# A change to a kernel

A Trainium2 kernel in raw Bass. Each change is traced through the code before it is run; then its result is given, and at the end why.

## The inputs

The reference program's inputs, by name, type and shape:

~~~text
x: float32 [8, 1024, 512]
condB_zX: float32 [8]
condB_zY: float32 [8]
condB_zR: float32 [8]
itok_B_0_2: int32 [8]
itok_B_0_7: int32 [8]
itok_B_0_6: int32 [8]
L1_cond_W1: float32 [512, 128]
L1_cond_b1: float32 [128]
L1_cond_v: float32 [128]
L2_cond_weight: float32 [8, 512, 512]
L2_cond_bias: float32 [8, 512]
L3_cond_down_w: float32 [8, 512, 128]
L3_cond_down_b: float32 [8, 128]
L3_cond_up_w: float32 [8, 128, 512]
L3_cond_up_b: float32 [8, 512]
L3_cond_ln_g: float32 [8, 512]
L3_cond_ln_b: float32 [8, 512]
~~~

## The kernel

This version passes the check below. Parts that the changes do not touch are left out, as marked.

~~~python
from contextlib import ExitStack
import numpy as np
import concourse.bass as bass
from concourse import mybir
F32 = mybir.dt.float32
F32R = mybir.dt.float32r
I32 = mybir.dt.int32
ALU = mybir.AluOpType
ACT = mybir.ActivationFunctionType
AX = mybir.AxisListType
P = 128
BIG = -1.0e30
EPS = 1e-5
TABLE = 4
Z_X, Z_Y, CENTRE, MINUS_R = range(TABLE)
def wait_past(eng, sem, count):
    if isinstance(count, int) and count <= 0:
        return
    eng.wait_ge(sem, count)
class Chain:
    def __init__(self, sem, per_batch):
        self.sem, self.per_batch, self.n = sem, per_batch, 0
# ... lines 23 to 30 left out
def build(nc, x, condB_zX, condB_zY, condB_zR, itok_B_0_2, itok_B_0_7, itok_B_0_6,
          L1_W1, L1_b1, L1_v, L2_w, L2_b, L3_dw, L3_db, L3_uw, L3_ub, L3_g, L3_b, out):
    B, S, D = x.shape
    A = L1_W1.shape[1]
    NJ = S // P
    KD = D // P
# ... lines 37 to 44 left out
    with ExitStack() as ctx:
        def sb(name, shape, dt=F32):
            return ctx.enter_context(nc.sbuf_tensor(name, shape, dt))
        def ps(name, cols):
            return ctx.enter_context(nc.psum_tensor(name, [P, cols], F32))
        def sem(name):
            return ctx.enter_context(nc.semaphore(name))
        ident = sb("ident", [P, P])
        masks = sb("masks", [P, 3, MASK])
        ones = sb("ones", [P, P])
# ... lines 55 to 71 left out
        x2f = sb("x2f", [P, 2, S])
        x1, x1t, x2h, x2l = [], [], [], []
        for q in range(2):
# ... lines 75 to 79 left out
            x2h.append(sb(f"x2h{q}", [P, KD, S], F32R))
        wn_wd = sb("wn_wd", [P, KD + 1, D])
        wn = wn_wd[:, 0:KD, :]
        wd = wn_wd[:, KD, :].rearrange("p (k a) -> p k a", a=P)
# ... lines 84 to 86 left out
        vh = sb("vh", [P, KD, P], F32R)
        vl = sb("vl", [P, KD, P], F32R)
        wu = sb("wu", [P, D])
        wuh = sb("wuh", [P, 2, D], F32R)
        wul = sb("wul", [P, 2, D], F32R)
# ... lines 92 to 97 stand in the diff
        up_row = sb("up_row", [P, D])
        zf = x2f[:, 0, :]
# ... lines 100 to 119 left out
        front_ps = ctx.enter_context(nc.psum_tensor("front_ps", [P, NF, 512], F32))
        pair_a = front_ps[:, 0:2, :].rearrange("p b n -> p (b n)")
        pair_b = front_ps[:, 2:4, :].rearrange("p b n -> p (b n)")
        cbank = front_ps[:, 4, :]
        hidden_ps = (cbank, pair_a[:, 0:512])
        scalars = pair_a[:, 0:3 * B]
        row_ps = [ys[0][:, :], ys[1][:, :], ys[2][:, :], cbank] * 2
        W_PARTS = ((0, 1), (2,), (3,))
        w_ps = (pair_b, cbank, pair_a[:, 0:D])
        w0_ps = (ys[0], ys[1], ys[2], ys[0])
# ... lines 130 to 136 stand in the diff
        NG = len(GROUPS)
        off = [0]
# ... lines 139 to 168 left out
        ones_made = sem("ones_made")
        scalars_ps = sem("scalars_ps")
# ... lines 171 to 176 stand in the diff
        mask_loaded = sem("mask_loaded")
        up_loaded = sem("up_loaded")
# ... lines 179 to 191 left out
        sb_read = sem("sb_read")
# ... lines 193 to 206 left out
        x2h_ready = sem("x2h_ready")
        x2l_ready = sem("x2l_ready")
        wn_ready = sem("wn_ready")
        v_ps = sem("v_ps")
# ... lines 211 to 216 stand in the diff
        banks_cleared = sem("banks_cleared")
        wtl_ready = sem("wtl_ready")
# ... lines 219 to 252 left out
        def blk(j):
            return slice(j * P, (j + 1) * P)
# ... lines 255 to 265 left out
        def _(sp):
# ... lines 267 to 322 left out
            def load_linear(n):
                subject, profile, _ = tokens[n]
# ... lines 325 to 331 stand in the diff
                    "s (k p) -> p (s k)", p=P), allow_slow_non_contiguous=True).then_inc(wt_loaded, 16)
                wait_past(sp, bz_ready, n)
                sp.dma_start(bd_col[:, :], L3_db[bass.ds(profile, 1), :].rearrange("s p -> p s")
                             ).then_inc(wt_loaded, 16)
# ... lines 336 to 350 left out
            def opening():
# ... lines 352 to 359 left out
                load_linear(0)
# ... lines 361 to 368 left out
                load_scale(0)
# ... lines 370 to 379 stand in the diff
                load_next_tokens(2)
# ... lines 381 to 390 stand in the diff
                    load_next_tokens(m + 1)
# ... lines 392 to 395 left out
        def _(pool):
# ... lines 397 to 435 left out
            def add_below(m, c):
                r0, size = c * 2 * P, 2 * P
                pool.wait_ge(above_loaded[c], 16 * ABOVE_DMAS[c] * m)
                def add(dst, lo, hi):
# ... lines 440 to 444 left out
                    pool.dma_start(dst, src, accum_op=ALU.add).then_inc(below_added[c], 16)
# ... lines 446 to 452 left out
            def left_and_right(m, c):
                pool.wait_ge(halo, NC * m + c + 1)
                wait_past(pool, l0_done, NC * m + c - 1)
                pool.tensor_tensor(xd[:, c % 2, :, :], xn[:, c, :, 0:D], xn[:, c, :, 2:D + 2],
                                   ALU.add).then_inc(pool_a, 1)
            def start_sum(n):
                pool.wait_ge(row_loaded, 48 * n + 48)
                row = start_row[:, n % 2, :]
                pool.tensor_tensor(row, row, up_row[:, :], ALU.add).then_inc(start_ready, 1)
            def rest_difference(n):
                pool.wait_ge(row_loaded, 48 * n + 48)
                row = rest_row[:, n % 2, :]
                pool.tensor_tensor(row, row, up_row[:, :], ALU.subtract).then_inc(rest_ready, 1)
# ... lines 466 to 470 left out
            def finish(b, t):
                pool.wait_ge(scaled, NJ * b + t + 1)
                pool.wait_ge(base_stored[t % XB], 16 * (NJ // XB * b + t // XB) + 32)
                pool.dma_start(out[bass.ds(b, 1), blk(t), :].rearrange("b p d -> p (b d)"),
                               o_sb[:, t % OB, :], accum_op=ALU.add).then_inc(stored[t % OB], 16)
            def rest_up(n, q):
                pool.wait_ge(wuh_ready, n + 1)
                pool.tensor_tensor(wul[:, q, :], wu[:, :], wuh[:, q, :].bitcast(F32),
                                   ALU.subtract).then_inc(wul_ready, 1)
            def rest_x2(n, q, k):
                pool.wait_ge(x2h_ready, KD * n + k + 1)
                pool.wait_ge(x2s, NG * (KD * n + k + 1))
                pool.tensor_tensor(x2l[q][:, k, :], x2f[:, k % 2, :], x2h[q][:, k, :].bitcast(F32),
                                   ALU.subtract).then_inc(x2l_ready, 1)
# ... lines 485 to 487 left out
            def first():
# ... lines 489 to 492 left out
                left_and_right(1, 1)
# ... lines 494 to 505 stand in the diff
                if m is not None:
# ... lines 507 to 513 left out
                rest_up(n, q)
# ... lines 515 to 559 left out
        def _(pe):
            mm = pe.matmul
# ... lines 562 to 580 left out
            def fill(bank):
                pe.wait_ge(edges_clear, 1)
                mm(bank, filler[:, 0:P], filler, start=True, stop=True).then_inc(rows_filled, 1)
# ... lines 584 to 586 left out
            def spread_scalars():
                pe.wait_ge(scalars_in, 16 * SCALAR_DMAS)
                pe.wait_ge(ones_made, 1)
                mm(scalars, ones[0:1, :], raw3[0:1, :, :].rearrange("p q b -> p (q b)"), start=True, stop=True
                   ).then_inc(scalars_ps, 1)
            def sum_sides(t):
                pe.wait_ge(rows_seeded, t + 1)
                if t == 0:
                    pe.wait_ge(sides_made, 1)
                mm(row_ps[t], sides, xn[:, t // 2, t % 2, 1:D + 1], start=False, stop=False, skip_group_check=True)
            def sum_ends(t):
                if t == 0:
                    pe.wait_ge(ends_ready, 1)
                    pe.wait_ge(edges_split, 2)
                mm(row_ps[t], ends[:, t, :], edge_parts, start=False, stop=True, skip_group_check=True
                   ).then_inc(rows_summed, 1)
            def score_hidden(n, q, h):
# ... lines 604 to 610 left out
                for k in range(KD):
                    ins = mm(hidden_ps[h], w1[:, k, :], x1t[q][:, k, half(h)],
                             start=k == 0, stop=k == KD - 1)
                ins.then_inc(h_ps, 1)
            def spread_scores(n, h):
                pe.wait_ge(th_ready, 2 * n + h + 1)
                pe.wait_ge(x1t_ready, NC * n + 3)
                mm(pair_b[:, half(h)], v_col[:, 0:1].to_broadcast([P, P]), th[:, half(h)], start=True, stop=True
                   ).then_inc(sc_ps, 1)
            def scores_by_row(n):
                pe.wait_ge(th_ready, 2 * n + 2)
                for j in range(NJ):
                    ins = mm(SN[:, j:j + 1], th[:, blk(j)], v_col[:, :], start=True, stop=True)
# ... lines 624 to 638 stand in the diff
                pe.wait_ge(ex_ready, n + 1)
                mm(ZG, ones[:, :], E_ROW, start=True, stop=True).then_inc(g_ps, 1)
            def transpose_w(n, part):
                if part == 0:
                    pe.wait_ge(x2s, KD * NG * (n + 1))
                for hb in W_PARTS[part]:
                    if hb == 3:
                        pe.wait_ge(zf_ready, 4 * n + 4)
                    for ob in range(KD):
                        ins = pe.transpose(w_ps[part][:, (hb - W_PARTS[part][0]) * D + ob * P:
                                                      (hb - W_PARTS[part][0]) * D + (ob + 1) * P],
                                           wn[:, ob, blk(hb)], ident[:, :])
                ins.then_inc(wt_ps, 1)
            def transpose_first_w(hb):
                pe.wait_ge(wn_ready, 1)
                pe.wait_ge(rows_taken, NJ)
                if hb == 3:
                    pe.wait_ge(wtl_ready, 1)
                for ob in range(KD):
                    ins = pe.transpose(w0_ps[hb][:, blk(ob)], wn[:, ob, blk(hb)], ident[:, :])
                ins.then_inc(wt_ps, 1)
            def clear_banks():
                pe.wait_ge(wtl_ready, 4)
                for t in range(YB):
                    ins = mm(ys[t][:, :], ends[0:1, 3, :], zh[0:1, 0:D], start=True, stop=True)
# ... lines 664 to 677 stand in the diff
            def pool_blocks(n, q, k, groups):
                for g in groups:
# ... lines 680 to 689 left out
                    for j in range(j0, j1):
                        o = (j - j0) * (P + 1)
                        ins = mm(front_ps[:, GROUP_BANK[k % 2][g], o:o + P + 1], x1[q][:, k, j, :],
                                 pt[:, j, :], start=True, stop=True)
                if g == NG - 1:
                    ins.then_inc(p_mm, 1)
# ... lines 696 to 702 stand in the diff
                        ins = split_product(pair_a[:, half(h)], (
                            (vh[:, k, :], x2h[q][:, k, half(h)]), (vl[:, k, :], x2h[q][:, k, half(h)]),
                            (vh[:, k, :], x2l[q][:, k, half(h)])), k == 0, k == KD - 1)
                    if k == KD - 1:
                        ins.then_inc(z_ps, 1)
            def linear(b, q, t):
                y = bank(b, t)
                pe.wait_ge(y_seeded, NJ * b + t + 1)
                for k in range(KD):
                    if t == 0 and (k != 1 or b == 0):
                        pe.wait_ge(wtl_ready, w_parts(b) + ((1, 1, 2, 3) if b else (1, 2, 3, 4))[k])
                    ins = split_product(y[:, :], (
                        (x2h[q][:, k, blk(t)], wth[:, k, :]), (x2h[q][:, k, blk(t)], wtl[:, k, :]),
                        (x2l[q][:, k, blk(t)], wth[:, k, :])), False, k == KD - 1)
                ins.then_inc(y_ps, 1)
            def adapter_up(b, q, t):
# ... lines 719 to 724 left out
                ins = split_product(y[:, :], (
                    (zh[:, blk(t)], wuh[:, q, :]), (zh[:, blk(t)], wul[:, q, :]),
                    (zl[:, blk(t)], wuh[:, q, :])), False, True)
# ... lines 728 to 735 stand in the diff
                sum_sides(0)
                keep_warm()
                sum_sides(1)
# ... lines 739 to 752 stand in the diff
                sum_sides(7)
                sum_ends(7)
# ... lines 755 to 758 left out
                spread_scores(0, 0)
# ... lines 760 to 774 stand in the diff
                pool_blocks(0, 0, 1, (0, 1))
                pool_blocks(0, 0, 1, (2,))
# ... lines 777 to 784 stand in the diff
                transpose_x1(1, 1, 1)
                linear(0, 0, 1)
# ... lines 787 to 794 left out
                scores_by_row(1)
# ... lines 796 to 803 stand in the diff
                transpose_p(n, 1)
# ... lines 805 to 810 left out
                linear(b, 1 - q, 4)
# ... lines 812 to 814 left out
                linear(b, 1 - q, 5)
# ... lines 816 to 863 left out
        def _(act):
            def copy(dst, src):
                return act.activation(dst, src, ACT.Identity)
            def reflect(m, c):
                act.wait_ge(x_loaded[c], 16 * m + 16)
                copy(xn[:, c, :, 0:D + 2:D + 1], xn[:, c, :, 2:D:D - 3]).then_inc(halo, 1)
            def scale_rows(m, c):
                act.wait_ge(below_added[c], 16 * BELOW_DMAS[c] * m)
                act.activation(xu[:, c, :, :], xu[:, c, :, :], ACT.Identity,
                               scale=scalar(Z_Y, m)).then_inc(scaled_rows, 1)
# ... lines 874 to 882 left out
            def scale_edges():
# ... lines 884 to 886 left out
                act.activation(edges_y, edges, ACT.Identity, scale=zy).then_inc(edges_scaled, 1)
                act.activation(edge_parts[0:EDGE, :], edges, ACT.Identity, scale=zy).then_inc(edges_split, 1)
# ... lines 889 to 892 left out
            def seed_rows(c):
# ... lines 894 to 897 left out
                for j in range(2):
                    act.activation(row_ps[2 * c + j], xd[:, c % 2, j, :], ACT.Identity,
                                   scale=scalar(Z_X, 0)).then_inc(rows_seeded, 1)
            def centre(m, c):
                act.wait_ge(around, NC * (m - 1) + c + 1)
                act.activation(xd[:, c % 2, :, :], xn[:, c, :, 1:D + 1], ACT.Identity,
                               bias=scalar(CENTRE, m), scale=scalar(MINUS_R, m)
                               ).then_inc(c_done, 1)
# ... lines 906 to 911 left out
            def hidden(n, h):
                wait_past(act, p_mm, KD * n)
                act.wait_ge(h_ps, 2 * n + h + 1)
                act.activation(th[:, half(h)], hidden_ps[h], ACT.Tanh,
                               bias=b1_col[:, 0:1]).then_inc(th_ready, 1)
# ... lines 917 to 920 left out
            def row_exps(n):
                act.wait_ge(negm_ready, n + 1)
                for j in range(NJ):
                    ins = act.activation(pn[:, blk(j)], pn[:, blk(j)], ACT.Exp, bias=NEGM[:, j:j + 1],
                                         accum_out=ZD[:, j:j + 1])
                ins.then_inc(p_exp, 1)
# ... lines 927 to 933 stand in the diff
                act.wait_ge(wt_ps, w_parts(n) + part + 1)
                wait_past(act, y_ps, NJ * n)
                copy(wth[:, lo:hi, :], w_ps[part].rearrange("p (k q) -> p k q", k=hi - lo)
                     ).then_inc(wth_ready, 1)
            def round_first_w(hb):
                act.wait_ge(wt_ps, hb + 1)
                copy(wth[:, hb, :], w0_ps[hb][:, :]).then_inc(wth_ready, 1)
            def round_up(n, q):
                act.wait_ge(up_loaded, 16 * n + 16)
                wait_past(act, y_free, NJ * (n - 1))
                copy(wuh[:, q, :], wu[:, :]).then_inc(wuh_ready, 1)
# ... lines 945 to 950 left out
            def keep_alpha(n):
                act.wait_ge(al_ps, n + 1)
                wait_past(act, x2s, KD * NG * n)
                copy(alb[:, :], pair_b[:, :]).then_inc(alb_ready, 1)
            def round_x2(n, q, k):
                act.wait_ge(x2s, NG * (KD * n + k + 1))
                copy(x2h[q][:, k, :], x2f[:, k % 2, :]).then_inc(x2h_ready, 1)
            def adapter_relu(n, h):
                act.wait_ge(bz_ready, n + 1)
                act.wait_ge(z_ps, 2 * n + h + 1)
                wait_past(act, u_ps, NJ * n - NJ // 2 + h * (NJ // 2))
                act.activation(zf[:, half(h)], pair_a[:, half(h)], ACT.Relu,
                               bias=bz[:, 0:1]).then_inc(zf_ready, 1)
                act.activation(zh[:, half(h)], pair_a[:, half(h)], ACT.Relu,
                               bias=bz[:, 0:1]).then_inc(zf_ready, 1)
            def seed(b, t):
                act.wait_ge(start_ready, b + 1)
                if NJ * b + t < YB:
                    act.wait_ge(banks_cleared, 1)
                else:
                    act.wait_ge(y_free, NJ * b + t - YB + 1)
                copy(bank(b, t)[:, :], start_row[:, b % 2, :]).then_inc(y_seeded, 1)
            def scale(b, t):
                o = o_sb[:, t % OB, :]
                act.wait_ge(rstd_ready, NJ * b + t + 1)
                act.wait_ge(y_free, NJ * b + t + 1)
                act.activation(o, o, ACT.Identity, scale=rstd[:, t % OB:t % OB + 1]).then_inc(scaled, 1)
            def store_base(b, t):
                act.wait_ge(x3_ready, NJ * b + t + 1)
                act.dma_start(out[bass.ds(b, 1), blk(t), :].rearrange("b p d -> p (b d)"),
                              x3[:, t % XB, :]).then_inc(base_stored[t % XB], 16)
            def store_last(t):
                act.wait_ge(last_sum, t - FIRST_LAST + 1)
                act.dma_start(out[LAST:LAST + 1, blk(t), :].rearrange("b p d -> p (b d)"),
                              o_sb[:, t % OB, :]).then_inc(last_stored[t % OB], 16)
            def opening():
                load_scalars()
                load_edges()
                reflect(0, 0)
                square(0)
                square(1)
                seed_rows(0)
# ... lines 993 to 1001 stand in the diff
                keep_x1t(0, 0, 0)
# ... lines 1003 to 1005 left out
                hidden(0, 0)
                hidden(0, 1)
# ... lines 1008 to 1010 left out
                round_first_w(2)
# ... lines 1012 to 1054 stand in the diff
                small_exps(n)
                if m is not None:
                    reflect(m, 1)
                row_exps(n)
                round_v(n)
                keep_p(n, 0)
                store_base(b, 2)
                keep_alpha(n)
                keep_p(n, 1)
                seed(b, 4)
                scale(b, 1)
                if m is not None:
                    reflect(m, 2)
# ... lines 1068 to 1141 left out
        def _(dve):
# ... lines 1143 to 1146 left out
            def clear_tiles():
                dve.memset(filler, 0.0).then_inc(edges_clear, 1)
                dve.memset(edges, 0.0).then_inc(edges_clear, 1)
                dve.memset(ones[:, :], 1.0).then_inc(ones_made, 1)
                dve.memset(ends_f, 0.0).then_inc(edges_clear, 1)
                dve.wait_ge(strip_made, 1)
                dve.tensor_tensor(beside, strip[:, 0:P], strip[:, 2:P + 2],
                                  ALU.add).then_inc(beside_made, 1)
            def write_table():
# ... lines 1156 to 1164 left out
                centre = table[:, CENTRE, :]
# ... lines 1166 to 1168 left out
                dve.tensor_tensor(centre, centre, zr, ALU.add).then_inc(table_made, 1)
                dve.wait_ge(table_made, 1)
            def make_sides():
                dve.wait_ge(beside_made, 1)
                dve.tensor_scalar(beside, beside, scalar(Z_Y, 0), None, ALU.mult).then_inc(beside_made, 1)
                dve.wait_ge(beside_made, 2)
                dve.scalar_tensor_tensor(out=sides, in0=strip[:, 1:P + 1], scalar=scalar(CENTRE, 0),
                                         in1=beside, op0=ALU.mult, op1=ALU.add).then_inc(sides_made, 1)
            def make_ends():
                dve.wait_ge(ends_made, 1)
                dve.tensor_copy(ends, ends_f).then_inc(ends_ready, 1)
            def split_edges():
                dve.wait_ge(edges_scaled, 1)
                dve.wait_ge(edges_split, 1)
                dve.tensor_tensor(edge_parts[EDGE:2 * EDGE, :], edges_y, edge_parts[0:EDGE, :].bitcast(F32),
                                  ALU.subtract).then_inc(edges_split, 1)
            def add_sides(c):
                dve.wait_ge(halo, c + 1)
                wait_past(dve, rows_seeded, 2 * c - 2)
                dve.tensor_tensor(xd[:, c % 2, :, :], xn[:, c, :, 0:D], xn[:, c, :, 2:D + 2],
                                  ALU.add).then_inc(sides_added, 1)
            def add_around(m, c):
                dve.wait_ge(scaled_rows, NC * (m - 1) + c + 1)
                dve.wait_ge(pool_a, NC * (m - 1) + c + 1)
                dve.scalar_tensor_tensor(out=xu[:, c, :, :], in0=xd[:, c % 2, :, :], scalar=scalar(Z_X, m),
                                         in1=xu[:, c, :, :], op0=ALU.mult, op1=ALU.add
                                         ).then_inc(around, 1)
# ... lines 1196 to 1206 left out
            def times_x(m, c):
                dve.wait_ge(c_done, NC * (m - 1) + c + 1)
                dve.tensor_tensor(xd[:, c % 2, :, :], xd[:, c % 2, :, :], xn[:, c, :, 1:D + 1],
                                  ALU.mult).then_inc(own_done, 1)
            def diffuse(m, q, c):
                dve.wait_ge(own_done, NC * (m - 1) + c + 1)
                wait_past(dve, y_ps, NJ * (m - 2) + 2 * c + 2)
                dve.tensor_tensor(x1[q][:, :, 2 * c:2 * c + 2, :].rearrange("p k j i -> p j k i"),
                                  xd[:, c % 2, :, :].rearrange("p j (k i) -> p j k i", i=P),
                                  xu[:, c, :, :].rearrange("p j (k i) -> p j k i", i=P),
                                  ALU.add).then_inc(l0_done, 1)
# ... lines 1218 to 1226 stand in the diff
                wait_past(dve, pt_ps, 2 * n)
                spread = pair_b[:, half(h)].rearrange("p (j l) -> p j l", l=P)
# ... lines 1229 to 1232 left out
                front.mark(dve.tensor_tensor(pn[:, half(h)].rearrange("p (j l) -> p j l", l=P),
                                             spread, own_mask, ALU.add))
                dve.tensor_reduce(MI[:, 4 * h:4 * h + 4], spread, AX.X, ALU.max).then_inc(sb_read, 1)
            def maxima(n):
# ... lines 1237 to 1239 left out
                dve.wait_ge(sb_read, 2 * n + 2)
                mi_all = MI.rearrange("p (o i) -> p o i", o=1).to_broadcast([P, NJ, NJ])
                front.mark(dve.tensor_tensor(by_j(KM), by_j(mask[:, P:P + NB]), mi_all, ALU.add))
# ... lines 1243 to 1245 left out
                front.mark(dve.tensor_tensor(ARG[:, 0:NJ], SN, MI, ALU.subtract))
# ... lines 1247 to 1249 left out
                front.mark(dve.tensor_tensor(by_j(ARG[:, NJ:NJ + NB]), by_j(KM), mcar_all, ALU.subtract))
                front.wait(dve, n)
                wait_past(dve, p_exp, n)
                dve.tensor_scalar(NEGM, M, -1.0, None, ALU.mult).then_inc(negm_ready, 1)
# ... lines 1254 to 1260 stand in the diff
                dve.wait_ge(ex_ready, n + 1)
                front.mark(dve.tensor_tensor(prod[:, 0, :, :], ZG.rearrange("p (o i) -> p o i", o=1
                                             ).to_broadcast([P, NJ, NJ]), by_j(KAP), ALU.mult))
                front.wait(dve, n)
                dve.tensor_reduce(CC[:, 0:NJ], prod[:, 0, :, :], AX.X, ALU.add).then_inc(cc_ready, 1)
            def row_weights(n):
                dve.wait_ge(cc_ready, n + 1)
                front.mark(dve.tensor_tensor(ZT, ALH, CC[:, 0:NJ], ALU.mult))
                dve.wait_ge(p_exp, n + 1)
                front.wait(dve, n)
                front.mark(dve.tensor_tensor(ZT2, ZT, ZD, ALU.add))
                front.wait(dve, n)
                front.mark(dve.tensor_tensor(ZT, ZT2, mask[:, P + NB:MASK], ALU.mult))
# ... lines 1274 to 1277 left out
                dve.tensor_tensor(AL, ALH, RZ, ALU.mult).then_inc(al_ready, 1)
            def probabilities(n, h):
                for j in range(4 * h, 4 * h + 4):
                    ins = dve.scalar_tensor_tensor(out=pn[:, blk(j)], in0=pn[:, blk(j)],
                                                   scalar=RZ[:, j:j + 1], in1=ident[:, :],
# ... lines 1283 to 1291 stand in the diff
                dve.tensor_tensor(wtl[:, lo:hi, :], w_ps[part].rearrange("p (k q) -> p k q", k=hi - lo),
                                  wth[:, lo:hi, :].bitcast(F32), ALU.subtract).then_inc(wtl_ready, 1)
            def rest_first_w(hb):
                dve.wait_ge(wth_ready, hb + 1)
                dve.tensor_tensor(wtl[:, hb, :], w0_ps[hb][:, :], wth[:, hb, :].bitcast(F32),
                                  ALU.subtract).then_inc(wtl_ready, 1)
            def carry_products(n, k):
                dve.wait_ge(p_mm, KD * n + k + 1)
                for g, (j0, j1) in enumerate(GROUPS):
                    sums = front_ps[:, GROUP_BANK[k % 2][g], 0:(j1 - j0) * (P + 1)].rearrange(
                        "p (o i c) -> p o i c", o=1, c=P + 1)[:, :, :, P]
                    ins = dve.tensor_tensor(prod[:, k % 2, :, j0:j1], sums.to_broadcast([P, NJ, j1 - j0]),
                                            by_j(KAP)[:, :, j0:j1], ALU.mult)
                ins.then_inc(products_made, 1)
            def carry(k):
                return CC[:, (k + 1) * NJ:(k + 2) * NJ]
            def carry_sums(n, k):
                dve.wait_ge(products_made, KD * n + k + 1)
                dve.tensor_reduce(carry(k), prod[:, k % 2, :, :], AX.X, ALU.add).then_inc(carry_made, 1)
            def add_carry(n, k, g):
                if g == GROUP_ORDER[0]:
                    wait_past(dve, x2h_ready, KD * n + k - 1)
                    wait_past(dve, x2l_ready, KD * n + k - 1)
# ... lines 1315 to 1319 left out
                for j in range(j0, j1):
                    o = (j - j0) * (P + 1)
                    ins = dve.scalar_tensor_tensor(
# ... lines 1323 to 1328 stand in the diff
                                  ALU.subtract).then_inc(zl_ready, 1)
            def moments(b, t):
# ... lines 1331 to 1343 left out
                dve.tensor_scalar(ve[:, r:r + 1], mv[:, r, 1:2], EPS, None, ALU.add).then_inc(ve_ready, 1)
            def subtract_mean(b, q, t):
                dve.wait_ge(g_loaded[b % 2], 16 * (b // 2) + 16)
                dve.scalar_tensor_tensor(out=o_sb[:, t % OB, :], in0=bank(b, t)[:, :],
                                         scalar=mv[:, t % OB, 0:1], in1=g_row[:, q, :],
                                         op0=ALU.subtract, op1=ALU.mult).then_inc(y_free, 1)
            def keep_x3(b, t):
                dve.wait_ge(rest_ready, b + 1)
                dve.wait_ge(y_ps, NJ * b + t + 1)
                if b == LAST and t - XB >= FIRST_LAST:
                    dve.wait_ge(last_sum, t - XB - FIRST_LAST + 1)
                else:
                    dve.wait_ge(base_stored[t % XB], 16 * (NJ // XB * b + t // XB) + 16)
                dve.tensor_tensor(x3[:, t % XB, :], bank(b, t)[:, :], rest_row[:, b % 2, :],
                                  ALU.add).then_inc(x3_ready, 1)
            def sum_last(t):
# ... lines 1360 to 1362 left out
                o = o_sb[:, t % OB, :]
# ... lines 1364 to 1396 stand in the diff
                carry_products(0, 0)
                carry_sums(0, 0)
                add_carry(0, 0, 2)
                add_carry(0, 0, 0)
                add_carry(0, 0, 1)
                carry_products(0, 1)
                carry_sums(0, 1)
                add_carry(0, 1, 2)
# ... lines 1405 to 1432 stand in the diff
                mask_scores(1, 0)
                mask_scores(1, 1)
            def steady(b, n, m, q):
                maxima(n)
                moments(b, 1)
                block_weights(n)
                subtract_mean(b, 1 - q, 1)
                keep_x3(b, 2)
                row_weights(n)
                adapter_bias(n)
                rest_v(n)
                probabilities(n, 0)
                probabilities(n, 1)
                keep_x3(b, 3)
# ... lines 1447 to 1499 left out
                if m is not None:
                    times_x(m, 2)
                    add_around(m, 3)
                    diffuse(m, 1 - q, 2)
                keep_x3(n, 0)
                if m is not None:
                    times_x(m, 3)
                    diffuse(m, 1 - q, 3)
                rest_z(n, 0)
                keep_x3(n, 1)
                moments(n, 0)
# ... lines 1511 to 1516 stand in the diff
                    mask_scores(m, 1)
            def last():
                moments(LAST, 1)
                subtract_mean(LAST, 1, 1)
                keep_x3(LAST, 2)
                keep_x3(LAST, 3)
# ... lines 1523 to 1525 left out
                keep_x3(LAST, 4)
# ... lines 1527 to 1564 left out
~~~

## The check

Each version is built for the chip and then run in the instruction-level simulator with its race detector on. The run must end, and the outputs must be finite and agree with the reference within bounds. A version can fail by a data race, a semaphore race, a deadlock, NaN or inf, wrong values, a read of memory that it has not written, or a refusal by the build. The simulator fills memory that was never written with NaN and refuses most reads of bytes that still belong to an earlier tile.

## Change 1, to the kernel above

~~~diff
--- before.py
+++ after.py
@@ -92,6 +92,7 @@
         b_col = sb("b_col", [P, KD])
         bd_col = sb("bd_col", [P, 1])
         bz = sb("bz", [P, 1])
+        down_b = sb("down_b", [P, P])
         g_row = sb("g_row", [P, 2, D])
         start_row = sb("start_row", [P, 2, D])
         rest_row = sb("rest_row", [P, 2, D])
@@ -130,7 +131,10 @@
         def w_parts(n):
             return 3 * n + (1 if n else 0)
         SN, ZG = cbank[:, 0:NJ], cbank[:, NJ:2 * NJ]
-        BZ = pair_a[:, 512:513]
+        def v_bank(n):
+            return (pair_a if n else pair_b)[:, 0:KD * P]
+        def bz_bank(n):
+            return (pair_a if n else pair_b)[:, 512:513]
         GROUPS = ((0, 3), (3, 6), (6, 8))
         GROUP_BANK = ((0, 1, 2), (3, 4, 2))
         GROUP_ORDER = (2, 0, 1)
@@ -171,6 +175,7 @@
         products_made = sem("products_made")
         carry_made = sem("carry_made")
         wt_loaded = sem("wt_loaded")
+        wn_loaded = sem("wn_loaded")
         row_loaded = sem("row_loaded")
         start_ready = sem("start_ready")
         rest_ready = sem("rest_ready")
@@ -211,6 +216,7 @@
         vh_ready = sem("vh_ready")
         vl_ready = sem("vl_ready")
         bz_ps = sem("bz_ps")
+        down_b_made = sem("down_b_made")
         bz_ready = sem("bz_ready")
         wt_ps = sem("wt_ps")
         wth_ready = sem("wth_ready")
@@ -325,7 +331,7 @@
                 wait_past(sp, wt_ps, w_parts(n))
                 wait_past(sp, bz_ps, n)
                 sp.dma_start(wn, L2_w[bass.ds(subject, 1), :, :].rearrange(
-                    "s (k p) h -> p (s k) h", p=P)).then_inc(wt_loaded, 16)
+                    "s (k p) h -> p (s k) h", p=P)).then_inc(wn_loaded, 16)
                 sp.dma_start(wd, L3_dw[bass.ds(profile, 1), :, :].rearrange(
                     "s (k p) h -> p (s k) h", p=P)).then_inc(wt_loaded, 16)
                 sp.dma_start(b_col[:, :], L2_b[bass.ds(subject, 1), :].rearrange(
@@ -370,10 +376,10 @@
                 load_tokens(1)
             def first():
                 load_rows(1)
+                load_linear(1)
                 load_scale(1)
                 load_next(1, 0)
                 load_mask(1)
-                load_linear(1)
                 load_next(1, 1)
                 load_next(1, 2)
                 load_next(1, 3)
@@ -381,10 +387,10 @@
             def steady(b, n, m, q):
                 if m is not None:
                     load_rows(m)
+                    load_linear(m)
                     load_scale(m)
                     load_next(m, 0)
                     load_mask(m)
-                    load_linear(m)
                     load_next(m, 1)
                     load_next(m, 2)
                     load_next(m, 3)
@@ -494,12 +500,11 @@
                 add_below(1, 2)
                 add_below(1, 3)
                 left_and_right(1, 2)
-                start_sum(0)
+                rest_up(0, 0)
                 rest_x2(0, 0, 0)
                 rest_x2(0, 0, 1)
+                start_sum(0)
                 rest_x2(0, 0, 2)
-                rest_x2(0, 0, 3)
-                rest_up(0, 0)
                 left_and_right(1, 3)
                 root(0, 0)
             def steady(b, n, m, q):
@@ -624,15 +629,17 @@
                 ins.then_inc(sn_ps, 1)
             def down_through_w(n):
                 pe.wait_ge(wn_ready, n + 1)
+                pe.wait_ge(wt_loaded, 48 * n + 48)
                 pe.wait_ge(th_ready, 2 * n + 2)
+                if n == 0:
+                    pe.wait_ge(sb_read, 2)
                 for hb in range(KD):
                     for ob in range(KD):
-                        ins = mm(pair_a[:, blk(hb)], wn[:, ob, blk(hb)], wd[:, ob, :],
+                        ins = mm(v_bank(n)[:, blk(hb)], wn[:, ob, blk(hb)], wd[:, ob, :],
                                  start=ob == 0, stop=ob == KD - 1)
                 ins.then_inc(v_ps, 1)
-                for ob in range(KD):
-                    ins = mm(BZ, wd[:, ob, :], b_col[:, ob:ob + 1], start=ob == 0, stop=ob == KD - 1)
-                ins.then_inc(bz_ps, 1)
+                pe.wait_ge(down_b_made, KD * n + KD)
+                mm(bz_bank(n), down_b[:, :], ones[:, 0:1], start=True, stop=True).then_inc(bz_ps, 1)
             def block_sums(n):
                 if n == 0:
                     pe.wait_ge(const_made, CONST_MADE)
@@ -664,14 +671,18 @@
                 ins.then_inc(banks_cleared, 1)
             def transpose_p(n, h):
                 pe.wait_ge(pn_ready, 2 * n + h + 1)
-                pe.wait_ge(vl_ready, n + 1)
-                pe.wait_ge(bz_ready, n + 1)
+                if n:
+                    pe.wait_ge(vl_ready, n + 1)
+                    pe.wait_ge(bz_ready, n + 1)
                 for j in range(4 * h, 4 * h + 4):
                     ins = pe.transpose(pair_a[:, blk(j)], pn[:, blk(j)], ident[:, :])
                 ins.then_inc(pt_ps, 1)
             def transpose_alpha(n):
                 pe.wait_ge(al_ready, n + 1)
                 pe.wait_ge(sb_read, 2 * n + 2)
+                if n == 0:
+                    pe.wait_ge(vl_ready, 1)
+                    pe.wait_ge(bz_ready, 1)
                 for j in range(NJ):
                     ins = pe.transpose(pair_b[:, blk(j)], AL[:, j:j + 1].to_broadcast([P, P]), ident[:, :])
                 ins.then_inc(al_ps, 1)
@@ -696,7 +707,7 @@
             def adapter_down(n, q):
                 pe.wait_ge(x2s, KD * NG * n + 3 * NG)
                 pe.wait_ge(vl_ready, n + 1)
-                for h, ks in ((0, (0, 1, 2)), (1, (0, 1, 2)), (0, (3,)), (1, (3,))):
+                for h, ks in ((0, (0, 1)), (1, (0, 1)), (0, (2,)), (1, (2,)), (0, (3,)), (1, (3,))):
                     for k in ks:
                         if h == 0:
                             pe.wait_ge(x2l_ready, KD * n + k + 1)
@@ -728,8 +739,8 @@
                 ins.then_inc(u_ps, 1)
             def opening():
                 fill(ys[0][:, :])
+                spread_scalars()
                 keep_warm()
-                spread_scalars()
                 fill(ys[1][:, :])
                 fill(ys[2][:, :])
                 fill(cbank)
@@ -739,14 +750,14 @@
                 sum_ends(0)
                 sum_sides(2)
                 sum_ends(1)
+                sum_ends(2)
                 sum_sides(3)
-                sum_ends(2)
                 sum_ends(3)
                 transpose_x1(0, 0, 0)
                 sum_sides(4)
                 sum_ends(4)
+                sum_sides(5)
                 transpose_x1(0, 0, 1)
-                sum_sides(5)
                 sum_ends(5)
                 sum_sides(6)
                 sum_ends(6)
@@ -760,15 +771,15 @@
                 spread_scores(0, 1)
                 transpose_first_w(0)
                 transpose_first_w(1)
+                transpose_first_w(2)
                 scores_by_row(0)
-                transpose_first_w(2)
+                down_through_w(0)
                 block_sums(0)
-                down_through_w(0)
+                transpose_p(0, 0)
                 transpose_first_w(3)
-                transpose_p(0, 0)
             def first():
+                transpose_p(0, 1)
                 transpose_alpha(0)
-                transpose_p(0, 1)
                 pool_blocks(0, 0, 0, (0,))
                 pool_blocks(0, 0, 0, (1,))
                 pool_blocks(0, 0, 0, (2,))
@@ -777,8 +788,8 @@
                 pool_blocks(0, 0, 2, (0, 1))
                 pool_blocks(0, 0, 2, (2,))
                 pool_blocks(0, 0, 3, (0, 1))
+                clear_banks()
                 pool_blocks(0, 0, 3, (2,))
-                clear_banks()
                 adapter_down(0, 0)
                 linear(0, 0, 0)
                 transpose_x1(1, 1, 0)
@@ -796,8 +807,8 @@
                 linear(0, 0, 2)
                 block_sums(1)
                 down_through_w(1)
+                linear(0, 0, 3)
                 adapter_up(0, 0, 2)
-                linear(0, 0, 3)
                 transpose_p(1, 0)
             def steady(b, n, m, q):
                 transpose_alpha(n)
@@ -927,7 +938,7 @@
             def round_v(n):
                 act.wait_ge(v_ps, n + 1)
                 wait_past(act, z_ps, 2 * n)
-                copy(vh[:, :, :], pair_a[:, 0:KD * P].rearrange("p (k q) -> p k q", k=KD)
+                copy(vh[:, :, :], v_bank(n).rearrange("p (k q) -> p k q", k=KD)
                      ).then_inc(vh_ready, 1)
             def round_w(n, part):
                 lo, hi = W_PARTS[part][0], W_PARTS[part][-1] + 1
@@ -993,9 +1004,9 @@
                 reflect(0, 1)
                 scale_edges()
                 reflect(0, 2)
+                reflect(0, 3)
                 seed_rows(1)
                 seed_rows(2)
-                reflect(0, 3)
                 square(2)
                 seed_rows(3)
                 square(3)
@@ -1012,43 +1023,43 @@
             def first():
                 reflect(1, 0)
                 reflect(1, 1)
+                reflect(1, 2)
                 small_exps(0)
                 row_exps(0)
+                round_v(0)
                 scale_rows(1, 0)
-                round_v(0)
                 scale_rows(1, 1)
-                reflect(1, 2)
                 centre(1, 0)
                 keep_p(0, 0)
+                reflect(1, 3)
                 keep_p(0, 1)
                 keep_alpha(0)
+                scale_rows(1, 2)
                 round_first_w(3)
                 round_x2(0, 0, 0)
                 round_x2(0, 0, 1)
                 round_x2(0, 0, 2)
+                centre(1, 1)
                 round_x2(0, 0, 3)
-                scale_rows(1, 2)
-                centre(1, 1)
-                reflect(1, 3)
+                scale_rows(1, 3)
                 seed(0, 0)
                 seed(0, 1)
                 adapter_relu(0, 0)
-                scale_rows(1, 3)
                 adapter_relu(0, 1)
-                seed(0, 2)
                 centre(1, 2)
                 keep_x1t(1, 1, 0)
+                store_base(0, 0)
                 keep_x1t(1, 1, 1)
                 centre(1, 3)
                 round_up(1, 1)
+                seed(0, 2)
+                hidden(1, 0)
                 keep_x1t(1, 1, 2)
                 keep_x1t(1, 1, 3)
+                seed(0, 3)
+                scale(0, 0)
                 store_base(0, 1)
-                hidden(1, 0)
-                scale(0, 0)
-                seed(0, 3)
                 hidden(1, 1)
-                store_base(0, 0)
             def steady(b, n, m, q):
                 if m is not None:
                     reflect(m, 0)
@@ -1218,9 +1229,17 @@
             def add_identity(n):
                 if n == 0:
                     dve.wait_ge(const_made, 1)
-                dve.wait_ge(wt_loaded, 64 * n + 64)
+                dve.wait_ge(wn_loaded, 16 * n + 16)
                 ident_all = ident[:, :].rearrange("p (o h) -> p o h", o=1).to_broadcast([P, KD, P])
                 dve.tensor_tensor(w_diagonal, w_diagonal, ident_all, ALU.add).then_inc(wn_ready, 1)
+            def weigh_down(n):
+                dve.wait_ge(wt_loaded, 48 * n + 48)
+                wait_past(dve, bz_ps, n)
+                dve.tensor_scalar(down_b[:, :], wd[:, 0, :], b_col[:, 0:1], None, ALU.mult).then_inc(down_b_made, 1)
+                for ob in range(1, KD):
+                    dve.wait_ge(down_b_made, KD * n + ob)
+                    dve.scalar_tensor_tensor(out=down_b[:, :], in0=wd[:, ob, :], scalar=b_col[:, ob:ob + 1],
+                                             in1=down_b[:, :], op0=ALU.mult, op1=ALU.add).then_inc(down_b_made, 1)
             def mask_scores(n, h):
                 if h == 0:
                     dve.wait_ge(mask_loaded, 16 * n + 16)
@@ -1254,7 +1273,7 @@
                 dve.tensor_tensor(ARG[:, NJ + NB:], MCAR, M, ALU.subtract).then_inc(arg_ready, 1)
             def rest_v(n):
                 dve.wait_ge(vh_ready, n + 1)
-                dve.tensor_tensor(vl[:, :, :], pair_a[:, 0:KD * P].rearrange("p (k q) -> p k q", k=KD),
+                dve.tensor_tensor(vl[:, :, :], v_bank(n).rearrange("p (k q) -> p k q", k=KD),
                                   vh[:, :, :].bitcast(F32), ALU.subtract).then_inc(vl_ready, 1)
             def block_weights(n):
                 dve.wait_ge(g_ps, n + 1)
@@ -1283,9 +1302,10 @@
                                                    op0=ALU.mult, op1=ALU.add)
                 ins.then_inc(pn_ready, 1)
             def adapter_bias(n):
+                dve.wait_ge(wt_loaded, 48 * n + 48)
                 dve.wait_ge(bz_ps, n + 1)
                 wait_past(dve, zf_ready, 4 * n)
-                dve.tensor_tensor(bz[:, :], BZ, bd_col[:, :], ALU.add).then_inc(bz_ready, 1)
+                dve.tensor_tensor(bz[:, :], bz_bank(n), bd_col[:, :], ALU.add).then_inc(bz_ready, 1)
             def rest_w(n, part):
                 lo, hi = W_PARTS[part][0], W_PARTS[part][-1] + 1
                 dve.wait_ge(wth_ready, w_parts(n) + part + 1)
@@ -1323,6 +1343,11 @@
                         out=x2f[:, k % 2, blk(j)], in0=alb[:, blk(j)], scalar=carry(k)[:, j:j + 1],
                         in1=front_ps[:, GROUP_BANK[k % 2][g], o:o + P], op0=ALU.mult, op1=ALU.add)
                 ins.then_inc(x2s, 1)
+            def last_first_rest_x2():
+                dve.wait_ge(x2h_ready, KD)
+                dve.wait_ge(x2l_ready, KD - 1)
+                dve.tensor_tensor(x2l[0][:, KD - 1, :], x2f[:, (KD - 1) % 2, :],
+                                  x2h[0][:, KD - 1, :].bitcast(F32), ALU.subtract).then_inc(x2l_ready, 1)
             def rest_z(n, h):
                 dve.wait_ge(zf_ready, 4 * n + 2 * h + 2)
                 dve.tensor_tensor(zl[:, half(h)], zf[:, half(h)], zh[:, half(h)].bitcast(F32),
@@ -1364,33 +1389,34 @@
                 dve.scalar_tensor_tensor(out=o, in0=o, scalar=rstd[:, t % OB:t % OB + 1], in1=x3[:, t % XB, :],
                                          op0=ALU.mult, op1=ALU.add).then_inc(last_sum, 1)
             def opening():
+                make_ends()
                 write_table()
                 add_sides(0)
-                make_ends()
                 make_sides()
                 add_sides(1)
                 split_edges()
                 add_sides(2)
                 first_diffuse(0, 0)
+                add_sides(3)
                 first_diffuse(0, 1)
-                add_sides(3)
                 first_diffuse(0, 2)
+                add_identity(0)
                 first_diffuse(0, 3)
-                add_identity(0)
+                weigh_down(0)
                 mask_scores(0, 0)
                 mask_scores(0, 1)
             def first():
                 maxima(0)
                 rest_first_w(0)
-                block_weights(0)
                 rest_first_w(1)
                 rest_first_w(2)
+                block_weights(0)
+                adapter_bias(0)
                 row_weights(0)
                 probabilities(0, 0)
-                rest_v(0)
-                adapter_bias(0)
                 add_around(1, 0)
                 probabilities(0, 1)
+                rest_v(0)
                 add_around(1, 1)
                 times_x(1, 0)
                 diffuse(1, 1, 0)
@@ -1405,28 +1431,30 @@
                 add_carry(0, 1, 0)
                 add_carry(0, 1, 1)
                 carry_products(0, 2)
+                rest_first_w(3)
                 carry_sums(0, 2)
-                rest_first_w(3)
                 add_carry(0, 2, 2)
                 add_carry(0, 2, 0)
+                carry_products(0, 3)
                 add_carry(0, 2, 1)
-                carry_products(0, 3)
                 carry_sums(0, 3)
                 add_carry(0, 3, 2)
                 add_carry(0, 3, 0)
                 add_carry(0, 3, 1)
+                last_first_rest_x2()
                 times_x(1, 1)
+                add_around(1, 2)
                 diffuse(1, 1, 1)
-                add_around(1, 2)
+                rest_z(0, 0)
                 keep_x3(0, 0)
+                times_x(1, 2)
                 add_around(1, 3)
-                times_x(1, 2)
                 diffuse(1, 1, 2)
-                rest_z(0, 0)
-                keep_x3(0, 1)
                 times_x(1, 3)
                 diffuse(1, 1, 3)
                 rest_z(0, 1)
+                keep_x3(0, 1)
+                weigh_down(1)
                 moments(0, 0)
                 subtract_mean(0, 0, 0)
                 add_identity(1)
@@ -1511,6 +1539,7 @@
                 subtract_mean(n, q, 0)
                 if m is not None:
                     add_identity(m)
+                    weigh_down(m)
                 rest_z(n, 1)
                 if m is not None:
                     mask_scores(m, 0)
~~~

### Trace

**Step 1, the hunks in order.**
- New SBUF tile `down_b` [P, P], 512 B per partition.
- `BZ` becomes `bz_bank(n)`, and `v_bank(n)` is new. Batch 0 uses `pair_b` (`front_ps` banks 2 and 3); later batches use `pair_a` (banks 0 and 1).
- New semaphores `wn_loaded` and `down_b_made`. The `wn` DMA now counts on `wn_loaded`, so `wt_loaded` gets 48 per batch.
- SP: `load_linear` moves ahead of `load_scale` and `load_next`.
- Pool: `rest_up` and `start_sum` move, and `rest_x2(0,0,3)` is removed.
- PE: the bias product becomes one matmul on `down_b`. `transpose_p` waits for `vl_ready` and `bz_ready` only if `n`, `transpose_alpha` gains waits at 0, `adapter_down` splits k=2, and several calls move.
- ACT: reads `v_bank`; reflect, scale, seed, keep and hidden calls move.
- DVE: `weigh_down`, `last_first_rest_x2`, new waits and many moved calls.

**Step 2, load counts.** The printed DMAs on `wt_loaded` are `wd`, `b_col` and `bd_col`: 3 × 16 = 48. Waits are 48 for batch 0 and 96 for batch 1. `add_identity` needs only `wn` and waits `wn_loaded` 16n+16. `adapter_bias` reads `bd_col` and now has `dve.wait_ge(wt_loaded, 48 * n + 48)`. PE reads `wd` after the same count. Each wait asks for the full total, which is what the Trainium skill's DMA page requires for landed data.

**Step 3, `weigh_down`.** With KD = 4 (512 columns in a bank), n=0 increments `down_b_made` to 1, then waits 1, 2, 3 before the next in-place updates, ending at 4. For n=1, waits 5, 6, 7 end at 8. PE waits `KD * n + KD`. Does the next batch overwrite `down_b` under the matmul? `wait_past(dve, bz_ps, n)` bars it. Do `wd` and `b_col` get reloaded early? SP waits `bz_ps` n, and that matmul follows `down_b_made`. The product sums `down_b[k,m]` over k, which equals the former sum over `ob` and k. `ones` was written before `ones_made`, which PE waited on in `spread_scalars`.

**Step 4, batch 0 banks.** Banks 2 and 3 hold spread scores. `down_through_w(0)` waits `sb_read` 2, raised by the second reduction, behind the mask adds on DVE's strict FIFO. The V product lies in bank 2, bias in bank 3. ACT reads V, then DVE after `vh_ready`. The next writer, `transpose_alpha(0)`, waits `vl_ready` 1 and `bz_ready` 1. `transpose_p(0,0)` writes bank 0, last held by `hidden_ps[1]`; `th_ready` 2 was waited on earlier in PE order. Dropping its V waits is matched by V's move.

**Step 5, order in `first`: does the swap of transposes lock?** DVE runs `block_weights(0)` (needs `g_ps`, from `block_sums(0)` after `down_through_w(0)`), `adapter_bias(0)`, `row_weights(0)`, `probabilities(0,0)`. ACT has done `row_exps(0)` by then. PE does `transpose_p(0,0)`, then `transpose_first_w(3)`, bringing `wt_ps` to 4. `transpose_p(0,1)` needs `pn_ready` 2, and `rest_v(0)` follows on DVE, freeing `transpose_alpha(0)`. No ring.

**Step 6, SP move.** `load_linear(1)` waits `wt_ps` 4, `bz_ps` 1 and `bz_ready` 1. All need `row_exps(0)` at latest. Could `reflect(1,0)`, ahead of `row_exps(0)` on ACT, need `load_next(1,0)`? The body is left out. In the passing order `load_next(1,1)` already stood behind `load_linear(1)`, whose `bz_ps` 1 came after `block_sums(0)` and its `ex_ready` wait. If `small_exps(0)` supplies that, `reflect(1,1)` ahead of it could not have depended on `load_next(1,1)`. So these calls do not feed the reflects. `scale_rows(1,0)` stands after `row_exps(0)`, so even a dependence of it on `load_next` gives no ring through the waits of `load_linear(1)`. In `steady`, `add_identity(m)` already waited for the same loads.

**Step 7, last remainder.** `last_first_rest_x2` waits `x2h_ready` 4 and `x2l_ready` 3, then makes 4. `x2h_ready` 4 follows ACT's wait on `x2s` 12, so `x2f` slot 1 is complete. Pool gives 1 to 3; its next increment needs batch 1's `x2h_ready` 5, behind later DVE work. ACT reaches `round_x2(0,0,3)` after `centre(1,1)`, which needs `around` 2, made before the carries. The increments are ordered.

**Step 8, carries.** `carry_products(0,3)` now precedes `add_carry(0,2,1)`. It needs `p_mm` 4, so the k=3 group 2 matmul on bank 2, last read by `add_carry(0,2,2)` at `x2s` 7. Eight increments exist by then. The wait in `pool_blocks` is left out; one for 9 would lock, one for the bank's own reader would not. `GROUP_ORDER` (2, 0, 1) frees that shared bank first. `clear_banks` needs `wtl_ready` 4, given by `rest_first_w(3)` right after `carry_products(0,2)`.

**Step 9, adapter and seeds.** `adapter_down` starts only k=0 and closes k=3 in banks 0 and 1; its waits inside the loop are `x2l_ready` 1 to 4. `seed(0,3)` needs `y_free` 1 from `subtract_mean(0,0,0)`, and `linear(0,0,3)` follows it. `store_base(0,0)` needs `x3_ready` 1: `keep_x3(0,0)` comes after `rest_z(0,0)`, fed by the earlier `adapter_relu(0,0)`. `times_x(1,3)` needs `centre(1,3)`, which needs `around` 4 and the second kept transpose; `l0_done` 6 exists by then.

**Step 10, `hidden(1,0)` before `keep_x1t(1,1,2)`.** Half 0 uses chunks 0 and 1. PE's calls between are left out, as is the target of `keep_warm`, now right after `spread_scalars`. Neither shows a fault in print.

**Step 11, opening.** `add_sides(3)` needs `halo` 4 and `rows_seeded` 4; ACT now gives `reflect(0,3)` before `seed_rows(1)`. `sum_sides(5)` needs `rows_seeded` 6, reachable after `first_diffuse(0,0)`. `sum_ends(2)` closes `ys[2]` before `cbank` opens.

**Step 12, weighing.** No printed line gives a race or a ring. The riskiest new access is V in `pair_b`, closed by `sb_read` 2 before it and `vl_ready`/`bz_ready` in `transpose_alpha(0)` after it. The leading residual risk is a deadlock through an unseen wait in steps 8 or 10. The forecast is a pass.

Verdict before the run: it passes the check (chance of passing: 75 in 100).

### Result

The version passed the check. It also gave the right result on a Trainium2 chip.

## Why change 1 passed

A near version deadlocked:

~~~text
DeadlockException: Deadlock detected!
simulate(): machine quiescent with 48 timeline(s) still parked — deadlock:
  core 0 I-1717: parked on SemWait { wait: SyncWait { sync_type: semaphore, id: 155, ant_name: Some("pt_ready"), wait_mode: sem_ge_imm, wait_value: Some(1), wait_reg: None }, receive_overhead_ns: 29 }
  core 0 I-184: parked on SemWait { wait: SyncWait { sync_type: semaphore, id: 126, ant_name: Some("start_ready"), wait_mode: sem_ge_imm, wait_value: Some(1), wait_reg: None }, receive_overhead_ns: 0 }
[cut]
~~~

From that version to this one (the hunks that bear on the fault; 9 others are left out):

~~~diff
--- before.py
+++ after.py
@@ -501,9 +501,9 @@
                 add_below(1, 3)
                 left_and_right(1, 2)
-                start_sum(0)
+                rest_up(0, 0)
                 rest_x2(0, 0, 0)
                 rest_x2(0, 0, 1)
+                start_sum(0)
                 rest_x2(0, 0, 2)
-                rest_up(0, 0)
                 left_and_right(1, 3)
                 root(0, 0)
@@ -1024,41 +1024,41 @@
                 reflect(1, 0)
                 reflect(1, 1)
+                reflect(1, 2)
                 small_exps(0)
                 row_exps(0)
+                round_v(0)
                 scale_rows(1, 0)
-                round_v(0)
                 scale_rows(1, 1)
-                reflect(1, 2)
                 centre(1, 0)
                 keep_p(0, 0)
+                reflect(1, 3)
                 keep_p(0, 1)
                 keep_alpha(0)
+                scale_rows(1, 2)
                 round_first_w(3)
                 round_x2(0, 0, 0)
                 round_x2(0, 0, 1)
                 round_x2(0, 0, 2)
+                centre(1, 1)
                 round_x2(0, 0, 3)
-                scale_rows(1, 2)
-                centre(1, 1)
-                reflect(1, 3)
+                scale_rows(1, 3)
                 seed(0, 0)
                 seed(0, 1)
                 adapter_relu(0, 0)
-                scale_rows(1, 3)
                 adapter_relu(0, 1)
-                seed(0, 2)
                 centre(1, 2)
                 keep_x1t(1, 1, 0)
+                store_base(0, 0)
                 keep_x1t(1, 1, 1)
                 centre(1, 3)
                 round_up(1, 1)
+                seed(0, 2)
+                hidden(1, 0)
                 keep_x1t(1, 1, 2)
                 keep_x1t(1, 1, 3)
+                seed(0, 3)
+                scale(0, 0)
                 store_base(0, 1)
-                hidden(1, 0)
-                scale(0, 0)
-                seed(0, 3)
                 hidden(1, 1)
-                store_base(0, 0)
             def steady(b, n, m, q):
                 if m is not None:
@@ -1409,13 +1409,16 @@
                 maxima(0)
                 rest_first_w(0)
-                block_weights(0)
                 rest_first_w(1)
                 rest_first_w(2)
+                block_weights(0)
+                adapter_bias(0)
                 row_weights(0)
                 probabilities(0, 0)
+                add_around(1, 0)
                 probabilities(0, 1)
                 rest_v(0)
-                adapter_bias(0)
-                rest_first_w(3)
+                add_around(1, 1)
+                times_x(1, 0)
+                diffuse(1, 1, 0)
                 carry_products(0, 0)
                 carry_sums(0, 0)
@@ -1439,24 +1443,20 @@
                 add_carry(0, 3, 1)
                 last_first_rest_x2()
-                add_around(1, 0)
-                times_x(1, 0)
-                diffuse(1, 1, 0)
-                add_around(1, 1)
                 times_x(1, 1)
+                add_around(1, 2)
                 diffuse(1, 1, 1)
-                add_around(1, 2)
+                rest_z(0, 0)
                 keep_x3(0, 0)
+                times_x(1, 2)
                 add_around(1, 3)
-                times_x(1, 2)
                 diffuse(1, 1, 2)
-                rest_z(0, 0)
-                keep_x3(0, 1)
                 times_x(1, 3)
                 diffuse(1, 1, 3)
                 rest_z(0, 1)
+                keep_x3(0, 1)
+                weigh_down(1)
                 moments(0, 0)
                 subtract_mean(0, 0, 0)
                 add_identity(1)
-                weigh_down(1)
                 mask_scores(1, 0)
                 mask_scores(1, 1)
~~~

The weak place is the order in `first`. On ACT, `centre(1, 0)` stands before `keep_p(0, 0)` in both versions, and waits `act.wait_ge(around, NC * (m - 1) + c + 1)`, which is 1. `add_around(1, 0)` on DVE supplies it. In the passing version that call stands before `probabilities(0, 1)`, ahead of every carry.

The near version put it after `last_first_rest_x2()`. DVE then reached `rest_first_w(3)`, which needs `wth_ready` 4 from `round_first_w(3)`, behind `centre(1, 0)` on ACT. `keep_p(0, 0)` was blocked too, so the message's wait on `pt_ready` 1 very likely is PE before the pooling products. The printed message does not name the engines.

Its `start_ready` 1 fits a second effect. Pool's `left_and_right(1, 2)` needs `l0_done` 5, made by `diffuse(1, 1, 0)`, and `start_sum(0)` stands behind it. Even without the first ring, `add_carry(0, 2, 2)` needs `x2l_ready` 1 from `rest_x2(0, 0, 0)`, also behind that Pool call. The passing version has `add_around(1, 0)` ahead of `rest_first_w(3)`, which breaks the first ring, and `diffuse(1, 1, 0)` before `carry_products(0, 0)`, which breaks the second.

The rule comes from the code's waits and each queue's order; the Trainium skill's PSUM page gives strict FIFO for ScalarE and VectorE. The chip run was right.

The trace in hindsight. Step 7 came nearest: "`around` 2, made before the carries" is true, since `add_around(1, 1)` precedes `carry_products(0, 0)`. It was used only for the last remainder. No step followed `centre(1, 0)` to `keep_p(0, 0)`, or Pool's wait for `l0_done` 5, the two places the near version shows to be deadly.

The recounted values hold: 48 and 96 loads, `down_b_made` 4 and 8, `x2s` 7 then 8, `x2l_ready` 4, `l0_done` 6.

Steps 6, 8 and 10 rested on left-out lines: `load_next`, the wait in `pool_blocks`, some of PE's calls and the target of `keep_warm`. The pass settles those doubts for a deadlock in this version.

To carry over. When calls are reordered on several in-order queues, take each wait that stands ahead of a supplier on its queue (here `centre(1, 0)` before `keep_p(0, 0)`, and `left_and_right(1, 2)` before `rest_x2(0, 0, 0)`) and confirm that its own supplier does not stand behind a consumer of that later work.
